# A change to a kernel

A Trainium2 kernel in raw Bass. Each change is traced through the code before it is run; then its result is given, and at the end why.

## The inputs

From the reference program:

~~~python
kernel_name = 'mk_adaln_d1_jaxref_r8_19a4df'
~~~

The reference program's inputs, by name, type and shape:

~~~text
L0_attn_x: float32 [16, 256, 128]
L0_attn_Wq: float32 [128, 128]
L0_attn_Wk: float32 [128, 128]
L0_attn_Wv: float32 [128, 128]
L0_attn_Wo: float32 [128, 128]
L0_ffn_gate_w: float32 [8, 128]
L0_ffn_we_gate: float32 [8, 128, 128]
L0_ffn_we_up: float32 [8, 128, 128]
L0_ffn_we_down: float32 [8, 128, 128]
L0_ffn_ws_gate: float32 [256, 128]
L0_ffn_ws_up: float32 [256, 128]
L0_ffn_ws_down: float32 [128, 256]
L0_c: float32 [16, 128]
L0_wmod: float32 [128, 768]
~~~

## The kernel

This version passes the check below. Parts that the changes do not touch are left out, as marked.

~~~python
from contextlib import ExitStack
import numpy as np
import concourse.bass as bass
from concourse import mybir
F32 = mybir.dt.float32
F32R = mybir.dt.float32r
BF16 = mybir.dt.bfloat16
ALU = mybir.AluOpType
ACT = mybir.ActivationFunctionType
AX_X = mybir.AxisListType.X
P = 128
B, S, D = 16, 256, 128
NT = S // P
H, DK = 16, 8
NA, NG = 4, 4
E, I = 8, 128
NSH = 2
NX = NSH + E
CAP = -(-5 * B * S * 2 // (4 * E))
W = 32
KS = 3 * NG * DK
KM = KS + 2 * NG
NR = 12
NU = 6
NP = 5
NL = 2
NQ = 3
NV = 4
T = 2 * NT
G = B // 2
N = T * P
NH = 4
EPS = 1e-5
NEG = -1e30
SCALE = float(DK) ** -0.5
EULER = 2.718281828459045
ATTENTION_PERIOD, FEED_PERIOD = 16.0, 23.6
ONCE = {
    "act": """
        clear_v.0 -30.31, load_down 4.61, clear_k.1 10.83, clear_v.3 23.55, clear_v.2 25.89,
        get_first 26.03, clear_v.1 28.87, clear_k.2 29.00, w_load.0 45.73, w_high.0 73.90, w_load.1 112.27,
        w_high.1 116.32, w_load.2 122.83, w_high.2 128.44, w_load.3 135.50, w_high.3 143.45,
        w_load.4 165.34, w_high.4 185.69""",
    "dve": """
        gate_sizes 31.91""",
    "pool": """
        feed_constants -11.02, own_rows 10.94, ones_v.0 14.67, ones_rows 18.17, mask_rows 26.26,
        ones_v.2 37.81, ones_v.3 46.40, ones_v.1 46.94, clear_late 47.26, w_low.0 120.03, w_low.1 128.37,
        w_low.2 141.35, w_low.3 164.91, w_low.4 224.80""",
    "sp": """
        put_ones.0 -106.23, put_ones.1 3.38, put_gates 3.43, load_gates 19.33, put_ones.2 19.43""",
}
ATTENTION = {
    "pe": """
        x_turn 0.00, qk.0 3.36, qk.1 6.24, v 10.03, max.0 28.13, max.1 28.38, max.2 29.00, max.3 30.13,
        max.4 31.21, max.5 32.49, max.6 32.90, max.7 35.12, max.8 35.95, max.9 36.82, max.10 40.52,
        max.11 40.75, m_turn 44.08, exp.0 49.21, exp.1 49.85, exp.2 51.71, exp.3 52.61, exp.4 53.60,
        exp.5 55.34, exp.6 57.25, exp.7 58.03, exp.8 59.69, exp.9 59.79, values.0 60.45, values.1 60.45,
        exp.10 61.11, exp.11 63.13, values.2 64.71, values.3 64.72, values.4 66.30, o_turn 70.12,
        on_turn 73.04, wo 74.13""",
    "act": """
        h1 0.00, h1_high 0.95, hi 11.15, v_copy 12.93, m_copy 44.19, late_act.1 49.01, aexp.0 50.95,
        aexp.1 51.10, aexp.2 51.66, aexp.3 52.04, aexp.4 54.74, aexp.5 55.61, late_act.0 56.04,
        aexp.6 56.66, aexp.7 56.78, aexp.8 60.27, aexp.9 60.53, aexp.10 60.99, aexp.11 61.83, o_copy 67.23,
        on_copy 72.45""",
    "dve": """
        stats 0.00, norm 13.84, h1_low 17.07, rope.0 24.42, rope.1 28.58, dmax.0 46.11, dmax.1 46.19,
        dmax.2 47.66, dmax.3 47.71, dmax.4 47.91, dmax.5 48.75, dmax.6 49.71, dmax.7 55.07, dmax.8 56.56,
        dmax.9 57.52, dmax.10 61.08, dmax.11 61.24, neg 61.40, onorm 89.90, gated 93.68""",
    "pool": """
        rstd 0.00, add 22.38, lo 26.16, late_pool.2 63.19, late_pool.3 63.51, mask.0 66.77, mask.1 69.53,
        mask.2 70.64, mask.3 72.62, mask.4 74.75, mask.5 75.20, x1 95.74""",
    "sp": """
        put 0.00, get_q 0.74, get_k 3.23, get_late 20.93, m_put 25.10""",
}
FEED = {
    "pe": """
        x2_turn 276.66, logits 280.20, counts 290.81, comb_turn 295.93, gu.0 303.78, gu.1 303.91,
        gu.2 308.70, gu.3 311.03, down.0 312.14, down.1 313.07, gu.4 313.46, down.2 314.14, gu.5 314.50,
        gu.6 317.18, down.3 318.00, gu.7 320.87, gu.8 322.31, down.4 322.85, gu.9 323.76, down.5 326.18,
        down.6 327.02, down.7 327.13, down.8 327.77, down.9 332.21, y_turn 340.99""",
    "act": """
        h2 277.02, h2hi 287.89, silu.0 304.82, silu.1 305.25, silu.2 307.37, silu.3 312.57, silu.4 314.50,
        silu.5 315.37, silu.6 315.64, silu.7 318.62, silu.8 319.85, silu.9 325.36, y_copy 333.93""",
    "dve": """
        stats2 285.93, norm2 292.66, route.0 298.98, route.1 304.76, route.2 313.53, comb_copy 316.52,
# ... lines 87 to 94 left out
def stages_of(engine):
    due = []
    for plan, period, count in ((ONCE, 0.0, 1), (ATTENTION, ATTENTION_PERIOD, B), (FEED, FEED_PERIOD, G)):
        for entry in filter(None, plan.get(engine, "").split(",")):
            stage, time = entry.split()
            due += [(float(time) + period * n, stage, n) for n in range(count)]
    return [(stage, n) for _, stage, n in sorted(due)]
def pieces(i):
    return [slice(0, S), slice(S, N)] if i == G - 1 else [slice(0, N)]
def run(engine, stages, early=()):
    for stage, n in stages_of(engine):
        name, _, k = stage.partition(".")
        if (name, n) in early:
            continue
        if k:
            stages[name](n, int(k))
        else:
            stages[name](n)
def max_round(r):
    return (r // 3, 2 * (r % 3), 2) if r % 3 < 2 else (r // 3, 0, NG)
def exp_round(r):
    return r // 2, range(2 * (r % 2), 2 * (r % 2) + 2)
def block_kernel(nc, x, wqkv, wo, gate_w, wgu, wd, c, wmod, rope, out):
    gate_rows = nc.dram_tensor("gate_rows", [B, D], F32, kind="Internal").ap()
    qk_rows = nc.dram_tensor("qk_rows", [B, P, 4, S], F32, kind="Internal").ap()
    comb_rows = nc.dram_tensor("comb_rows", [G, T * E * P], F32, kind="Internal").ap()
    with ExitStack() as ctx:
        def sb(name, shape, dt=F32):
            return ctx.enter_context(nc.sbuf_tensor(name, shape, dt))
        def ps(name):
            return ctx.enter_context(nc.psum_tensor(name, [P, 512], F32))
        def sem(name):
            return ctx.enter_context(nc.semaphore(name))
# ... lines 128 to 150 left out
        mod = sb("mod", [P, B, 4])
        gb_raw = sb("gb_raw", [P, B])
        gb_neg = sb("gb_neg", [P, B])
        gb_sign = sb("gb_sign", [P, B])
        gb = sb("gb", [P, B])
        x_all = sb("x_all", [P, B * NT, D])
        gates_ends = sb("gates_ends", [P, B // 2, D])
        gates_mid = sb("gates_mid", [P, B // 2, D], F32R)
        st1 = sb("st1", [P, NT, 6])
        mv1 = sb("mv1", [P, NT, 2])
        ve1 = sb("ve1", [P, NT])
        rstd1 = sb("rstd1", [P, NT])
        xn1 = sb("xn1", [P, NT, D])
        h1T = sb("h1T", [P, S])
        h1_hi = sb("h1_hi", [P, S], F32R)
        h1_lo = sb("h1_lo", [P, S], F32R)
        turned = sb("turned", [P, 2, 2, S])
        qk = sb("qk", [P, 2, S])
        hilo = sb("hilo", [P, 2, 2, S], F32R)
        v_ones = [sb(f"v_ones{n}", [P, NT, H, W]) for n in range(NV)]
        q_all = [sb(f"q_all{n}", [P, NA, S], F32R) for n in range(NQ)]
        k_apart = [sb(f"k_apart{n}", [P, NA, NG, S], F32R) for n in range(NQ)]
        q_late = [sb(f"q_late{n}", [P, NA, NG, P], F32R) for n in range(NL)]
        k_late = [sb(f"k_late{n}", [P, NA, P], F32R) for n in range(NQ)]
        own_parts = sb("own_parts", [P, NA, NG])
# ... lines 176 to 213 left out
        on, onT = wqkv_sb[:, 0:2 * D].rearrange("p (c d) -> p c d", d=DK), wturn_sb
# ... lines 215 to 218 left out
        silu = halves(turned[:, :, :, :].rearrange("p j o q -> p (j o q)"))
        hid = halves(flat_v[(B - 4) % NV]) + halves(flat_v[(B - 3) % NV])
# ... lines 221 to 231 left out
        setup_pool, setup_dve, ident_ready, mask_ready, wturn_ready = (
            sem("setup_pool"), sem("setup_dve"), sem("ident_ready"), sem("mask_ready"), sem("wturn_ready"))
        k_clear, v_clear, v_ready_ones, ones_put = ([sem(f"{n}{p}") for p in range(count)] for n, count in
                                                    (("k_clear", NQ), ("v_clear", NV), ("v_ready_ones", NV),
                                                     ("ones_put", NQ)))
        zeros_made = sem("zeros_made")
        ones_made, rope_spread, rope_turned, rope_ready = (
            sem("ones_made"), sem("rope_spread"), sem("rope_turned"), sem("rope_ready"))
        w_hi_done, w_lo_done = sem("w_hi_done"), sem("w_lo_done")
        wqk_hi_done, wqk_lo_done, h1_hi_done, h1_lo_done = (
            sem("wqk_hi_done"), sem("wqk_lo_done"), sem("h1_hi_done"), sem("h1_lo_done"))
        w_loaded, route_consts = sem("w_loaded"), sem("route_consts")
        ln1_stats, ln1_mv, ln1_var, ln1_rstd, xn1_ready = (
            sem("ln1_stats"), sem("ln1_mv"), sem("ln1_var"), sem("ln1_rstd"), sem("xn1_ready"))
        xT1_ready, h1_copied, qk_ready, v_ready = sem("xT1_ready"), sem("h1_copied"), sem("qk_ready"), sem("v_ready")
        roped, v_copied, qk_added, hi_done, lo_done = (
            sem("roped"), sem("v_copied"), sem("qk_added"), sem("hi_done"), sem("lo_done"))
        hi_stored, lo_stored = sem("hi_stored"), sem("lo_stored")
        q_loaded, k_loaded = ([sem(f"{n}{p}") for p in range(NQ)] for n in ("q_loaded", "k_loaded"))
        late_clear, late_loaded = ([sem(f"{n}{p}") for p in range(NQ)] for n in ("late_clear", "late_loaded"))
        own_steps, own_made, late_even, late_odd = sem("own_steps"), sem("own_made"), sem("late_even"), sem("late_odd")
        max_scores, max_taken, max_hi, max_lo = sem("max_scores"), sem("max_taken"), sem("max_hi"), sem("max_lo")
        max_turned, max_copied, max_put = sem("max_turned"), sem("max_copied"), sem("max_put")
        exp_scores, exp_done, exp_masked, pv_done = (
            sem("exp_scores"), sem("exp_done"), sem("exp_masked"), sem("pv_done"))
# ... lines 257 to 274 left out
        def comb_all(i):
            return k_apart[(i + B - NQ) % NQ]
        RANKS, COMBS = 10, 7
        PARTS = NX * 2 * I // N
# ... lines 279 to 281 left out
        def _(sp):
            sp.dma_start(c_sb, c).then_inc(c_loaded, 16)
            sp.dma_start(x_all[:, 0:NT, :], x[0].rearrange("(t p) d -> p t d", p=P)).then_inc(x_first, 16)
            sp.dma_start(wmod_sb[:, :], wmod).then_inc(wmod_loaded, 16)
            for dst, src in ((wqkv_sb[:, :], wqkv),
# ... lines 287 to 290 left out
            tiles = x.rearrange("b (t p) d -> p (b t) d", p=P)
            sp.dma_start(x_all[:, NT:4 * NT, :], tiles[:, NT:4 * NT, :]).then_inc(x_early, 16)
            sp.dma_start(x_all[:, 4 * NT:, :], tiles[:, 4 * NT:, :]).then_inc(x_rest, 16)
            def put_gates(_):
                sp.wait_ge(gates_computed, 1)
                sp.dma_start(gate_rows, gate_mag).then_inc(gates_written, 16)
            def put_ones(_, n):
                sp.wait_ge(ones_made, 1)
                sp.wait_ge(k_clear[n], 1)
                sp.dma_start(k_apart[n][KS:KM, :, :, :].rearrange("r a g q -> r a (g q)").bitcast(F32),
                             max_ones.unsqueeze(1).to_broadcast([2 * NG, NA, NG * S])).then_inc(ones_put[n], 16)
            def load_gates(_):
                sp.wait_ge(gates_written, 16)
                for dst, first in ((gates_ends[:, 0:B // 4, :], 0), (gates_mid[:, :, :].bitcast(F32), B // 4),
                                   (gates_ends[:, B // 4:, :], 3 * B // 4)):
                    rows = gate_rows[first:first + dst.shape[1]].rearrange("b d -> (b d)")
                    sp.dma_start(dst.rearrange("p b d -> p (b d)"), rows.unsqueeze(0).to_broadcast([P, rows.shape[0]])
                                 ).then_inc(gates_loaded, 16)
            def put(b):
                for s, made, stored in ((0, hi_done, hi_stored), (1, lo_done, lo_stored)):
                    sp.wait_ge(made, b + 1)
                    sp.dma_start(qk_rows[b, :, 2 * s:2 * s + 2, :], hilo[:, s, :, :].bitcast(F32)).then_inc(stored, 16)
            def rows_of(b, lo, j):
                return qk_rows[b].rearrange("(a r) (s j) q -> r a s j q", a=NA, s=2)[:, :, lo, j, :]
            def get_q(b):
                if b >= NQ:
                    sp.wait_ge(exp_scores, NR * (b - NQ + 1))
                if b == 0:
                    return
                for slot, lo in enumerate((0, 0, 1)):
                    if slot % 2 == 0:
                        sp.wait_ge(lo_stored if lo else hi_stored, 16 * (b + 1))
                    sp.dma_start(q_all[b % NQ][W * slot:W * slot + W, :, :].bitcast(F32), rows_of(b, lo, 0)
                                 ).then_inc(q_loaded[b % NQ], 16)
            def get_k(b):
                if b < NQ:
                    sp.wait_ge(k_clear[b], 1)
                else:
                    sp.wait_ge(exp_scores, NR * (b - NQ + 1))
                for slot, lo in enumerate((0, 1, 0) if b else (0, 1)):
                    sp.wait_ge(lo_stored if lo else hi_stored, 16 * (b + 1))
                    for g in range(NG):
                        at = W * slot + DK * g
                        sp.dma_start(k_apart[b % NQ][at:at + DK, :, g, :].bitcast(F32),
                                     rows_of(b, lo, 1)[DK * g:DK * g + DK]).then_inc(k_loaded[b % NQ], 16)
            def m_put(b):
                sp.wait_ge(max_copied, b + 1)
                for a in range(NA):
                    sp.dma_start(q_all[b % NQ][KS:KM, a, :].bitcast(F32), mT[2 * NG * a:2 * NG * (a + 1), :]
                                 ).then_inc(max_put, 16)
            def get_late(b):
                sp.wait_ge(hi_stored, 16 * (b + 1))
                sp.wait_ge(lo_stored, 16 * (b + 1))
                if b < NQ:
                    sp.wait_ge(late_clear[b], 1)
                else:
                    sp.wait_ge(exp_scores, NR * (b - NQ + 1))
                for slot, lo in enumerate((0, 1, 0)):
                    sp.dma_start(k_late[b % NQ][W * slot:W * slot + W, :, :].bitcast(F32), rows_of(b, lo, 1)[:, :, P:S]
                                 ).then_inc(late_loaded[b % NQ], 16)
            def comb_put(i):
                sp.wait_ge(comb_copied, i + 1)
                sp.dma_start(comb_rows[i].rearrange("(r p) -> r p", p=P), combT[:, :]).then_inc(comb_stored, 16)
            def spread(i):
                sp.wait_ge(comb_stored, 16 * (i + 1))
                if i < NQ:
                    sp.wait_ge(exp_scores, NR * (B - NQ + i + 1))
                else:
                    sp.wait_ge(hid_weighed, E * (i - NQ + 1))
                sp.dma_start(comb_all(i)[:, :, :, :].rearrange("p a g q -> p (a g q)").bitcast(F32),
                             comb_rows[i].unsqueeze(0).to_broadcast([P, T * E * P])
                             ).then_inc(comb_spread[i % NQ], 16)
            def store(i):
                for j, cols in enumerate(pieces(i)):
                    tiles = slice(T * i + cols.start // P, T * i + cols.stop // P)
                    sp.wait_ge(out_ready, i + j + 1)
                    sp.dma_start(out.rearrange("b (t p) d -> p (b t) d", p=P)[:, tiles, :], x_all[:, tiles, :]
                                 ).then_inc(out_stored, 16)
# ... lines 369 to 372 left out
        def _(pool):
            g = nc.gpsimd
            n = 0
            def link(ins):
                nonlocal n
                n += 1
                ins.then_inc(setup_pool, 1)
                pool.wait_ge(setup_pool, n)
            def variance_power(b, mv, ve, rstd, ready, added, done):
                pool.wait_ge(ready, b + 1)
                g.tensor_scalar(ve[:, :], mv[:, :, 1], EPS, None, ALU.add).then_inc(added, 1)
                pool.wait_ge(added, b + 1)
                g.tensor_tensor(rstd[:, :], ve[:, :], minus_half[:, 0:ve.shape[1]], ALU.pow).then_inc(done, 1)
            def rstd_of(b):
                if b > 0:
                    pool.wait_ge(xn1_ready, NT * b)
                variance_power(b, mv1, ve1, rstd1, ln1_mv, ln1_var, ln1_rstd)
            link(g.memset(ident[:, :], 0.0))
            link(g.affine_select(out=ident[:, :], in_=ident[:, :], compare_op=ALU.not_equal, fill=1.0,
                                 base=0, pattern=[[-1, P]], channel_multiplier=1))
            g.tensor_copy(ident_b[:, :], ident[:, :]).then_inc(ident_ready, 1)
            link(g.memset(minus_half[:, :], -0.5))
            rstd_of(0)
            def mask_rows(_):
                link(g.memset(mask_q[:, :, :], 0.0))
                g.affine_select(out=mask_q[:, :, :], in_=mask_q[:, :, :], compare_op=ALU.is_ge, fill=NEG, base=0,
                                pattern=[[0, NA], [-1, P]], channel_multiplier=1).then_inc(mask_ready, 1)
            def clear_late(_):
                for n in range(NQ):
                    g.memset(k_late[n][:, :, :].bitcast(F32), 1.0).then_inc(late_clear[n], 1)
# ... lines 403 to 415 left out
            def late_by_pool(b, g2):
                pool.wait_ge(max_put, 16 * NA * (b + 1))
                pool.wait_ge(q_loaded[b % NQ], 16 * 3 * (b // NQ + 1))
                if b == 0:
                    pool.wait_ge(own_made, 1)
                if b >= NL:
                    pool.wait_ge(exp_scores, NR * (b - NL + 1))
                g.tensor_scalar(q_late[b % NL][0:KM, :, g2, :], q_all[b % NQ][0:KM, :, P:S].bitcast(F32),
                                own[0:KM, g2:g2 + 1], 1.0, ALU.mult, ALU.mult).then_inc(late_odd, 1)
            def ones_v(_, n):
                pool.wait_ge(v_clear[n], 1)
                pair = v_ones[n][:, :, :, :].rearrange("p t (c o) w -> p t c o w", o=2)
                for o in range(2):
                    for t in range(NT):
                        g.memset(pair[:, t, :, o, 16 * o + DK:16 * o + 2 * DK], 1.0).then_inc(v_ready_ones[n], 1)
            def ones_rows(_):
                ones = max_ones.rearrange("r (g q) -> r g q", g=NG)
                link(g.memset(ones, 1.0))
                link(g.affine_select(out=ones, in_=ones, compare_op=ALU.is_ge, fill=0.0,
                                     base=0, pattern=[[-2, NG], [0, S]], channel_multiplier=1))
                g.affine_select(out=ones, in_=ones, compare_op=ALU.is_ge, fill=0.0,
                                base=1, pattern=[[2, NG], [0, S]], channel_multiplier=-1).then_inc(ones_made, 1)
            def feed_constants(_):
                link(g.memset(before_b[:, :], 1.0))
                g.affine_select(out=before_b[:, :], in_=before_b[:, :], compare_op=ALU.is_gt, fill=0.0, base=0,
                                pattern=[[1, P]], channel_multiplier=-1).then_inc(route_consts, 1)
                g.memset(ones_b[:, :], 1.0).then_inc(route_consts, 1)
                link(g.memset(past[:, :, :], 0.0))
                link(g.memset(euler[:, :, :], EULER))
                for e in range(E):
                    g.memset(favour[:, e:e + 1], float(E - e)).then_inc(route_consts, 1)
            def add(b):
                pool.wait_ge(roped, 2 * (b + 1))
                if b > 0:
                    pool.wait_ge(hi_done, b)
                    pool.wait_ge(lo_done, b)
                g.tensor_tensor(qk[:, :, :], turned[:, :, 0, :], turned[:, :, 1, :], ALU.add).then_inc(qk_added, 1)
            def lo(b):
                pool.wait_ge(hi_done, b + 1)
                if b > 0:
                    pool.wait_ge(lo_stored, 16 * b)
                g.tensor_tensor(hilo[:, 1, :, :], qk[:, :, :], hilo[:, 0, :, :].bitcast(F32),
                                ALU.subtract).then_inc(lo_done, 1)
            def mask(b, u):
                v = (probs[u][:, :].rearrange("p (a q) -> p a q", a=NA)[:, :, 0:P] if u < NG else
                     probs[u][:, :].rearrange("p (a q) -> p a q", q=P))
                pool.wait_ge(exp_done, NR * b + 2 * u + 2)
                g.affine_select(out=v, in_=v, compare_op=ALU.is_ge, fill=0.0, base=0,
                                pattern=[[0, NA if u < NG else 2 * NA], [1, P]],
                                channel_multiplier=-1).then_inc(exp_masked, 1)
            def x1(b):
                pool.wait_ge(gated_ready, b + 1)
                tiles = x_all[:, NT * b:NT * b + NT, :]
                g.tensor_tensor(tiles, gated[:, :, :], tiles, ALU.add).then_inc(x1_ready, 1)
            def w_low(_, part):
                pool.wait_ge(w_hi_done, part + 1)
                g.tensor_tensor(wgu_lo[:, columns(part)], h2T,
                                wgu_hi[:, columns(part)].bitcast(F32), ALU.subtract).then_inc(w_lo_done, 1)
            def rstd2_of(i):
                if i > 0:
                    pool.wait_ge(xn2_ready, T * i)
                variance_power(i, mv2, ve2, rstd2, ln2_mv, ln2_var, ln2_rstd)
            def rexp(i):
                pool.wait_ge(ldif_done, i + 1)
                if i > 0:
                    pool.wait_ge(comb_steps, COMBS * i)
                g.tensor_tensor(ex[:, :, :], euler[:, :, :], ldif[:, :, :], ALU.pow).then_inc(route_exp, 1)
            def cum(i):
                if i > 0:
                    pool.wait_ge(counts_ready, i)
                    g.tensor_copy(past[:, 0, :], past[:, T, :]).then_inc(past_steps, 1)
                    pool.wait_ge(past_steps, (T + 1) * i)
                pool.wait_ge(sel_ready, i + 1)
                for t in range(T):
                    g.tensor_tensor(past[:, t + 1, :], past[:, t, :], sel_b[:, t, :], ALU.add
                                    ).then_inc(past_steps, 1)
                    pool.wait_ge(past_steps, (T + 1) * i + t + 1)
            def weigh(i, k):
                if k == NSH:
                    pool.wait_ge(comb_spread[i % NQ], 16 * (i // NQ + 1))
                pool.wait_ge(hid_ready, NX * i + k + 1)
                h = hid[(NX * i + k) % NH].rearrange("i (t p) -> i t p", t=T)
                w = comb_all(i)[:, :, :, :].rearrange("i a g q -> i (a g q)").bitcast(F32)
                g.tensor_tensor(h, h, w.rearrange("i (t e p) -> i e t p", t=T, e=E)[:, k - NSH],
                                ALU.mult).then_inc(hid_weighed, 1)
            run("pool", {"w_low": w_low, "mask_rows": mask_rows, "ones_rows": ones_rows, "clear_late": clear_late, "own_rows": own_rows,
                         "late_pool": late_by_pool, "ones_v": ones_v,
# ... lines 503 to 505 left out
        def _(act):
            s = nc.scalar
            act.wait_ge(c_loaded, 16)
            s.activation(c_th, c_sb, ACT.Tanh, scale=0.5).then_inc(c_tanh, 1)
            act.wait_ge(zeros_made, 1)
            def clear_k(_, n):
                s.activation(k_apart[n][:, :, :, :].rearrange("p a g q -> p (a g) q"),
                             zeros.unsqueeze(1).to_broadcast([P, NA * NG, S]), ACT.Copy).then_inc(k_clear[n], 1)
            def clear_v(_, n):
                s.activation(v_ones[n][:, :, :, :].rearrange("p t (c h) w -> p (t c) (h w)", h=DK),
                             zeros.unsqueeze(1).to_broadcast([P, NT * H // DK, S]), ACT.Copy).then_inc(v_clear[n], 1)
            clear_k(0, 0)
            act.wait_ge(qkv_loaded, 16 * 2)
            s.activation(wqk_hi[:, 0, :], wqkv_sb[:, 0:2 * D], ACT.Copy).then_inc(wqk_hi_done, 1)
            act.wait_ge(wturn_ready, 2)
            s.activation(wqk_hi[:, 1, :], wturn_sb[:, :], ACT.Copy).then_inc(wqk_hi_done, 1)
            def modulated(dst, src, b, which):
                return s.activation(dst, src, ACT.Identity, scale=mod[:, b, which:which + 1],
                                    bias=mod[:, b, which + 1:which + 2])
            def h1(b):
                if b == 0:
                    act.wait_ge(mod_stored, 1)
                else:
                    act.wait_ge(v_ready, b)
                    act.wait_ge(h1_lo_done, b)
                act.wait_ge(xT1_ready, b + 1)
                modulated(h1T[:, :], ps_a[:, 0:S], b, 0).then_inc(h1_copied, 1)
            def h1_high(b):
                act.wait_ge(h1_copied, b + 1)
                if b > 0:
                    act.wait_ge(qk_ready, 2 * b)
                s.activation(h1_hi[:, :], h1T[:, :], ACT.Copy).then_inc(h1_hi_done, 1)
            def v_copy(b):
                act.wait_ge(v_ready, b + 1)
                act.wait_ge(v_ready_ones[b % NV], 2 * NT)
                if b >= NV:
                    act.wait_ge(pv_done, NP * (b - NV + 1))
                val = ps_b[:, 0:S].rearrange("p (t c o d) -> p t c o d", t=NT, o=2, d=DK)
                vo = v_ones[b % NV][:, :, :, :].rearrange("p t (c o) w -> p t c o w", o=2)
                for o in range(2):
                    s.activation(vo[:, :, :, o, 16 * o:16 * o + DK], val[:, :, :, o, :], ACT.Copy
                                 ).then_inc(v_copied, 1)
            def hi(b):
                act.wait_ge(qk_added, b + 1)
                if b > 0:
                    act.wait_ge(hi_stored, 16 * b)
                s.activation(hilo[:, 0, :, :], qk[:, :, :], ACT.Copy).then_inc(hi_done, 1)
            def get_first(_):
                rows = qk_rows[0].rearrange("(a r) (s j) q -> r a s j q", a=NA, s=2)
                for slot, lo in enumerate((0, 0, 1)):
                    act.wait_ge(lo_stored if lo else hi_stored, 16)
                    s.dma_start(q_all[0][W * slot:W * slot + W, :, :].bitcast(F32), rows[:, :, lo, 0, :]
                                ).then_inc(q_loaded[0], 16)
                for g in range(NG):
                    at = 2 * W + DK * g
                    s.dma_start(k_apart[0][at:at + DK, :, g, :].bitcast(F32), rows[DK * g:DK * g + DK, :, 0, 1, :]
                                ).then_inc(k_loaded[0], 16)
            def m_copy(b):
                act.wait_ge(max_turned, b + 1)
                if b > 0:
                    act.wait_ge(max_put, 16 * NA * b)
                s.activation(mT[:, :], ps_t[0:2 * H, 0:S], ACT.Copy).then_inc(max_copied, 1)
            def exp(b, r):
                u, half = r // 2, r % 2
                act.wait_ge(exp_scores, NR * b + r + 1)
                if b > 0 and half == 0:
                    act.wait_ge(pv_done, NP * (b - 1) + min(u, NP - 1) + 1)
                elif half == 0 and u == NU - 1:
                    for n in range(NQ):
                        act.wait_ge(ones_put[n], 16)
                s.activation(probs[u][:, 512 * half:512 * half + 512], ps_s[2 + r % 2][:, :], ACT.Exp,
                             scale=SCALE).then_inc(exp_done, 1)
            def late_by_act(b, g):
                act.wait_ge(max_put, 16 * NA * (b + 1))
                act.wait_ge(q_loaded[b % NQ], 16 * 3 * (b // NQ + 1))
                if b == 0:
                    act.wait_ge(own_made, 1)
                if b >= NL:
                    act.wait_ge(exp_scores, NR * (b - NL + 1))
                s.activation(q_late[b % NL][0:KM, :, g, :], q_all[b % NQ][0:KM, :, P:S].bitcast(F32), ACT.Copy,
                             scale=own[0:KM, g:g + 1]).then_inc(late_even, 1)
            def o_copy(b):
                act.wait_ge(pv_done, NP * (b + 1))
                if b > 0:
                    act.wait_ge(o_turned, b)
                s.activation(oT[:, :, :].rearrange("p j q -> p (j q)"), ps_o[:, :], ACT.Copy).then_inc(o_copied, 1)
            def on_copy(b):
                act.wait_ge(on_turned, b + 1)
                if b > 0:
                    act.wait_ge(wo_ready, b)
                s.activation(onT[:, :], ps_t[:, 0:S], ACT.Copy).then_inc(on_copied, 1)
            def load_down(_):
                s.dma_start(wd_sb[:, :], wd).then_inc(ffn_loaded, 16)
            def w_load(_, part):
                if part:
                    act.wait_ge(w_lo_done, part)
                else:
                    act.wait_ge(mod_ready, 1)
                s.dma_start(h2T, wgu[:, columns(part)]).then_inc(w_loaded, 16)
            def w_high(_, part):
                act.wait_ge(w_loaded, 16 * (part + 1))
                s.activation(wgu_hi[:, columns(part)], h2T, ACT.Copy).then_inc(w_hi_done, 1)
            def h2(i):
                act.wait_ge(xT2_ready, i + 1)
                if i > 0:
                    act.wait_ge(h2_lo_done, i)
                    act.wait_ge(logits_ready, i)
                else:
                    act.wait_ge(w_lo_done, PARTS)
                for j in range(2):
                    modulated(h2T[:, S * j:S * j + S], ps_a[:, S * j:S * j + S], 2 * i + j, 2
                              ).then_inc(h2_copied, 1)
            def h2_high(i):
                act.wait_ge(h2_copied, 2 * (i + 1))
                if i >= 2:
                    act.wait_ge(up_ready, NX * (i - 1))
                elif i == 1:
                    act.wait_ge(gated_ready, 3 * B // 4)
                else:
                    act.wait_ge(hi_stored, 16 * B)
                    act.wait_ge(lo_stored, 16 * B)
                s.activation(h2_hi[i % 2][:, :], h2T[:, :], ACT.Copy).then_inc(h2_hi_done, 1)
            def silu_of(i, k):
                act.wait_ge(gate_ready, NX * i + k + 1)
                if NX * i + k >= 2:
                    act.wait_ge(hid_ready, NX * i + k - 1)
                else:
                    act.wait_ge(qk_added, B)
                s.activation(silu[k % 2], ps_s[2 * (k % 2)][:, :], ACT.Silu).then_inc(silu_done, 1)
            def y_copy(i):
                act.wait_ge(down_done, NX * (i + 1))
                if i > 0:
                    act.wait_ge(y_turned, i)
                else:
                    act.wait_ge(pv_done, NP * (B - 1))
                    act.wait_ge(gb_computed, 1)
                for j in range(2):
                    y = ps_b[:, S * j:S * j + S]
                    if i == G - 1:
                        act.wait_ge(down_done, NX * (i + 1) + j)
                        y = (ps_b, ps_o)[j][:, 0:S]
                    s.activation(gy[:, S * j:S * j + S], y, ACT.Copy,
                                 scale=gb[:, 2 * i + j:2 * i + j + 1]).then_inc(y_copied, 1)
            run("act", {"clear_k": clear_k, "clear_v": clear_v, "load_down": load_down, "get_first": get_first, "w_load": w_load, "w_high": w_high, "h1": h1, "h1_high": h1_high, "v_copy": v_copy, "hi": hi, "m_copy": m_copy, "aexp": exp, "late_act": late_by_act, "o_copy": o_copy,
                        "on_copy": on_copy, "h2": h2, "h2hi": h2_high, "silu": silu_of, "y_copy": y_copy})
        @block.vector
        def _(dve):
            v = nc.vector
            n = 0
            def link(ins):
                nonlocal n
                n += 1
                ins.then_inc(setup_dve, 1)
                dve.wait_ge(setup_dve, n)
            def layer_stats(b, count, first, st, mv, stats, done):
                for t in range(count):
                    v.bn_stats(st[:, t, :], x_all[:, first + t, :]).then_inc(stats, 1)
                dve.wait_ge(stats, count * (b + 1))
                for t in range(count):
                    ins = v.bn_aggr(mv[:, t, :], st[:, t, :])
                ins.then_inc(done, 1)
            def normalised(count, first, mv, rstd, dst, done):
                for t in range(count):
                    v.tensor_scalar(dst[:, t, :], x_all[:, first + t, :], mv[:, t, 0:1], rstd[:, t:t + 1],
                                    ALU.subtract, ALU.mult).then_inc(done, 1)
            def stats(b):
                if b == 0:
                    dve.wait_ge(x_first, 16)
                else:
                    dve.wait_ge(x_early if b < 4 else x_rest, 16)
                    dve.wait_ge(xn1_ready, NT * b)
                    dve.wait_ge(ln1_rstd, b)
                layer_stats(b, NT, NT * b, st1, mv1, ln1_stats, ln1_mv)
            def norm(b):
                dve.wait_ge(ln1_rstd, b + 1)
                if b > 0:
                    dve.wait_ge(xT1_ready, b)
                normalised(NT, NT * b, mv1, rstd1, xn1, xn1_ready)
            def magnitude(raw, minus, sign, out_, done):
                link(v.tensor_scalar(sign, raw, 0.0, 2.0, ALU.is_ge, ALU.mult))
                link(v.tensor_scalar(minus, raw, -1.0, None, ALU.mult))
                link(v.tensor_tensor(raw, minus, raw, ALU.max))
                link(v.tensor_scalar(raw, raw, 0.25, None, ALU.max))
                v.scalar_tensor_tensor(out_, sign, -1.0, raw, ALU.add, ALU.mult).then_inc(done, 1)
            v.memset(zeros, 0.0).then_inc(zeros_made, 1)
            dve.wait_ge(c_tanh, 1)
            link(v.tensor_scalar(c_th, c_th, 1.0, 0.5, ALU.add, ALU.mult))
            v.tensor_tensor(c_silu, c_th, c_sb, ALU.mult).then_inc(c_done, 1)
            stats(0)
            dve.wait_ge(cT_ready, 1)
            v.tensor_copy(cT[:, :], ps_o[:, 0:B]).then_inc(cT_copied, 1)
            norm(0)
            dve.wait_ge(qkv_loaded, 16 * 2)
            pairs = wqkv_sb[:, 0:2 * D].rearrange("p (n o) -> p n o", o=2)
            swapped = wturn_sb[:, :].rearrange("p (n o) -> p n o", o=2)
            for o in range(2):
                v.tensor_copy(swapped[:, :, o], pairs[:, :, 1 - o]).then_inc(wturn_ready, 1)
            for t in range(NT):
                for j in range(2):
                    v.tensor_copy(rope_rep[:, j, t, :, :], rope_sb[:, t, j, :].unsqueeze(1).to_broadcast([P, H, DK])
                                  ).then_inc(rope_spread, 1)
            dve.wait_ge(mod_ready, 1)
            mv = ps_o[:, 0:4 * B].rearrange("p (k b) -> p b k", b=B)
            for k in range(4):
# ... lines 710 to 721 left out
            dve.wait_ge(rope_ready, 1)
            def h1_low(b):
                dve.wait_ge(h1_hi_done, b + 1)
                if b > 0:
                    dve.wait_ge(qk_ready, 2 * b)
                v.tensor_tensor(h1_lo[:, :], h1T[:, :], h1_hi[:, :].bitcast(F32), ALU.subtract).then_inc(h1_lo_done, 1)
            def gate_sizes(_):
                dve.wait_ge(mod_stored, 2)
                magnitude(gate_raw, gate_neg, gate_sign, gate_mag, gates_computed)
                magnitude(gb_raw[:, :], gb_neg[:, :], gb_sign[:, :], gb[:, :], gb_computed)
            def rope_turn(b, j):
                bank = (ps_b, ps_a)[j]
                dve.wait_ge(qk_ready, 2 * b + j + 1)
                if b > 0:
                    dve.wait_ge(qk_added, b)
                else:
                    dve.wait_ge(rope_turned, 1)
                v.tensor_tensor(turned[:, j, :, :], bank[:, :].rearrange("p (o q) -> p o q", o=2), rope_tab[:, :, :],
                                ALU.mult).then_inc(roped, 1)
            def row_max(b, r):
                a, head, heads = max_round(r)
                dve.wait_ge(max_scores, NR * b + r + 1)
                if b > 0 and r == 0:
                    dve.wait_ge(max_lo, b)
                v.reduce_max(mx[:, 1 if heads == 2 else 0, NG * a + head:NG * a + head + heads],
                             ps_s[r % 2][:, :].rearrange("p (g q) -> p g q", g=heads), AX_X).then_inc(max_taken, 1)
            def neg(b):
                if b > 0:
                    dve.wait_ge(max_turned, b)
                dve.wait_ge(max_taken, NR * (b + 1))
                v.tensor_scalar(neg_mx[:, :, :, 0], mx[:, :, :], -1.0, None, ALU.mult).then_inc(max_hi, 1)
                dve.wait_ge(max_hi, b + 1)
                v.scalar_tensor_tensor(neg_mx[:, :, :, 1], mx[:, :, :], -1.0, neg_mx[:, :, :, 0].bitcast(F32),
                                       ALU.mult, ALU.subtract).then_inc(max_lo, 1)
            def onorm(b):
                dve.wait_ge(o_turned, b + 1)
                if b > 0:
                    dve.wait_ge(on_turned, b)
                o = ps_t[:, :].rearrange("p (c w) -> p c w", w=2 * DK)
                v.reciprocal(rden[:, :], o[:, :, DK]).then_inc(den_rec, 1)
                dve.wait_ge(den_rec, b + 1)
                v.tensor_tensor(on[:, :, :], o[:, :, 0:DK], rden[:, :].unsqueeze(2).to_broadcast([P, NT * H, DK]),
                                ALU.mult).then_inc(on_ready, 1)
            def gate_of(b):
                if B // 4 <= b < 3 * B // 4:
                    return gates_mid[:, b - B // 4, :].bitcast(F32)
                return gates_ends[:, b if b < B // 4 else b - B // 2, :]
            def gated_of(b):
                if b == 0:
                    dve.wait_ge(gates_loaded, 16 * 3)
                else:
                    dve.wait_ge(x1_ready, b)
                dve.wait_ge(wo_ready, b + 1)
                v.tensor_tensor(gated[:, :, :], ps_t[:, 0:S].rearrange("p (t d) -> p t d", t=NT),
                                gate_of(b).unsqueeze(1).to_broadcast([P, NT, D]), ALU.mult
                                ).then_inc(gated_ready, 1)
            def stats2(i):
                dve.wait_ge(x1_ready, 2 * i + 2)
                if i > 0:
                    dve.wait_ge(xn2_ready, T * i)
                    dve.wait_ge(ln2_rstd, i)
                layer_stats(i, T, T * i, st2, mv2, ln2_stats, ln2_mv)
            def norm2(i):
                dve.wait_ge(ln2_rstd, i + 1)
                if i > 0:
                    dve.wait_ge(xT2_ready, i)
                else:
                    dve.wait_ge(w_lo_done, PARTS)
                normalised(T, T * i, mv2, rstd2, xn2, xn2_ready)
            def route(i, k):
                (route_logits, route_ranks, route_weights)[k](i)
            wide = lambda t: t[:, :].unsqueeze(2).to_broadcast([P, T, E])
            def route_logits(i):
                dve.wait_ge(logits_ready, i + 1)
                if i > 0:
                    dve.wait_ge(route_exp, i)
                lg = ps_a[:, 0:T * E].rearrange("p (t e) -> p t e", t=T)
                v.reduce_max(lmax[:, :], lg, AX_X).then_inc(lmax_done, 1)
                dve.wait_ge(lmax_done, i + 1)
                v.tensor_tensor(ldif[:, :, :], lg, wide(lmax), ALU.subtract).then_inc(ldif_done, 1)
            def route_ranks(i):
                step = RANKS * i
                def then(ins):
                    nonlocal step
                    step += 1
                    ins.then_inc(rank_steps, 1)
                    dve.wait_ge(rank_steps, step)
# ... lines 809 to 825 left out
            def route_weights(i):
                step = COMBS * i
                dve.wait_ge(route_exp, i + 1)
                dve.wait_ge(rank_steps, RANKS * (i + 1))
                v.tensor_tensor(esel[:, :, :], ex[:, :, :], sel[:, :, :], ALU.mult).then_inc(comb_steps, 1)
                v.reduce_sum(esum[:, :], ex[:, :, :], AX_X).then_inc(comb_steps, 1)
                dve.wait_ge(comb_steps, step + 2)
# ... lines 833 to 843 left out
                if i > 0:
                    dve.wait_ge(comb_turned, i)
                v.tensor_tensor(comb[:, :, :], ekeep[:, :, :], wide(wrec), ALU.mult).then_inc(comb_steps, 1)
            def comb_copy(i):
                dve.wait_ge(comb_turned, i + 1)
                if i > 0:
                    dve.wait_ge(comb_stored, 16 * i)
                v.tensor_copy(combT[:, :], ps_a[0:T * E, P:2 * P]).then_inc(comb_copied, 1)
            def h2_low(i):
                dve.wait_ge(h2_hi_done, i + 1)
                if i >= 2:
                    dve.wait_ge(up_ready, NX * (i - 1))
                v.tensor_tensor(h2_lo[i % 2][:, :], h2T[:, :], h2_hi[i % 2][:, :].bitcast(F32), ALU.subtract
                                ).then_inc(h2_lo_done, 1)
            def hidden(i, k):
                dve.wait_ge(silu_done, NX * i + k + 1)
                dve.wait_ge(up_ready, NX * i + k + 1)
                if NX * i + k >= NH:
                    dve.wait_ge(down_done, NX * i + k - NH + 1)
                else:
                    dve.wait_ge(pv_done, NP * (B - 2))
                v.tensor_tensor(hid[(NX * i + k) % NH], silu[k % 2], ps_s[2 * (k % 2) + 1][:, :],
                                ALU.mult).then_inc(hid_ready, 1)
            def final(i):
                for j, cols in enumerate(pieces(i)):
                    dve.wait_ge(y_turned, i + j + 1)
                    tiles = x_all[:, T * i + cols.start // P:T * i + cols.stop // P, :]
                    turned_y = (ps_t, ps_a)[j][:, 0:cols.stop - cols.start]
                    v.tensor_tensor(tiles, turned_y.rearrange("p (t d) -> p t d", d=D), tiles, ALU.add
                                    ).then_inc(out_ready, 1)
            run("dve", {"gate_sizes": gate_sizes, "h1_low": h1_low, "stats": stats, "norm": norm, "rope": rope_turn, "dmax": row_max, "neg": neg,
                        "onorm": onorm, "gated": gated_of, "stats2": stats2, "norm2": norm2, "route": route,
                        "comb_copy": comb_copy, "h2lo": h2_low, "hid": hidden, "final": final}, {("stats", 0), ("norm", 0)})
        @block.tensor
        def _(pe):
            mm = nc.tensor.matmul
            tr = nc.tensor.transpose
            pe.wait_ge(c_done, 1)
            pe.wait_ge(ident_ready, 1)
            tr(ps_o[:, 0:B], c_silu, ident[0:B, 0:B]).then_inc(cT_ready, 1)
            def x_turn(b):
                pe.wait_ge(xn1_ready, NT * (b + 1))
                if b > 0:
                    pe.wait_ge(roped, 2 * b)
                for t in range(NT):
                    ins = tr(ps_a[:, t * P:t * P + P], xn1[:, t, :], ident[:, :])
                ins.then_inc(xT1_ready, 1)
            pe.wait_ge(cT_copied, 1)
            pe.wait_ge(wmod_loaded, 16)
# ... lines 893 to 902 left out
            def split_product(dst, w_hi, w_lo, x_hi, x_lo):
                mm(dst, w_hi, x_hi, start=True, stop=False)
                mm(dst, w_hi, x_lo, start=False, stop=False)
                return mm(dst, w_lo, x_hi, start=False, stop=True)
            def gu_product(bank, i, c0):
                return split_product(bank[:, :], wgu_hi[:, c0:c0 + I], wgu_lo[:, c0:c0 + I],
                                     h2_hi[i % 2][:, :], h2_lo[i % 2][:, :])
# ... lines 910 to 920 left out
            def v_project(b):
                pe.wait_ge(roped, 2 * b + 1)
                for t in range(NT):
                    ins = mm(ps_b[:, t * D:t * D + D], h1T[:, t * P:t * P + P], wqkv_sb[:, 2 * D:3 * D],
                             start=True, stop=True)
                ins.then_inc(v_ready, 1)
            def keep_busy(bank, count):
                for _ in range(count):
                    mm(bank[:, :], ident_b[:, :], ident_b[:, :].unsqueeze(1).to_broadcast([P, NG, P]), start=True,
                       stop=True)
# ... lines 931 to 953 left out
            def m_turn(b):
                pe.wait_ge(max_lo, b + 1)
                if b > 1:
                    pe.wait_ge(gated_ready, b - 1)
                if b > 0:
                    pe.wait_ge(max_copied, b)
                for t in range(NT):
                    ins = tr(ps_t[0:2 * H, t * P:t * P + P],
                             neg_mx[:, t, :, :].rearrange("p h o -> p (h o)").bitcast(F32), ident[:, :])
                ins.then_inc(max_turned, 1)
# ... lines 964 to 1005 left out
            def o_turn(b):
                pe.wait_ge(o_copied, b + 1)
                if b > 0:
                    pe.wait_ge(gated_ready, b)
                pe.wait_ge(max_copied, min(b + 2, B))
                for t in range(NT):
                    for j in range(2):
                        at = (2 * t + j) * P
                        ins = tr(ps_t[:, at:at + P], oT[:, j, t * P:t * P + P], ident[:, :])
                ins.then_inc(o_turned, 1)
            def on_turn(b):
                pe.wait_ge(on_ready, b + 1)
                for t in range(NT):
                    ins = tr(ps_t[:, t * P:t * P + P],
                             on[:, t * H:t * H + H, :].rearrange("p c d -> p (c d)"), ident[:, :])
                ins.then_inc(on_turned, 1)
            def project(b):
                pe.wait_ge(on_copied, b + 1)
                if b == 0:
                    pe.wait_ge(weights_loaded, 16 * 2)
                for t in range(NT):
                    ins = mm(ps_t[:, t * P:t * P + P], onT[:, t * P:t * P + P], wo_sb[:, :], start=True, stop=True)
                ins.then_inc(wo_ready, 1)
            def x2_turn(i):
                pe.wait_ge(xn2_ready, T * (i + 1))
                if i == 0:
                    pe.wait_ge(roped, 2 * B)
                else:
                    pe.wait_ge(comb_copied, i)
                for t in range(T):
                    ins = tr(ps_a[:, t * P:t * P + P], xn2[:, t, :], ident[:, :])
                ins.then_inc(xT2_ready, 1)
            def logits(i):
                pe.wait_ge(h2_copied, 2 * (i + 1))
                for t in range(T):
                    ins = mm(ps_a[:, t * E:t * E + E], h2T[:, t * P:t * P + P], gw_sb[:, :],
                             start=True, stop=True)
                ins.then_inc(logits_ready, 1)
            def counts(i):
                pe.wait_ge(past_steps, (T + 1) * i + T)
                if i == 0:
                    pe.wait_ge(route_consts, 2)
                at = ps_a[:, T * E:2 * T * E]
                mm(at, before_b[:, :], sel_b[:, :, :].rearrange("p t e -> p (t e)"), start=True, stop=False)
                mm(at, ones_b[:, :], past[:, 0:T, :].rearrange("p t e -> p (t e)"), start=False, stop=True
                   ).then_inc(counts_ready, 1)
            def comb_turn(i):
                pe.wait_ge(comb_steps, COMBS * (i + 1))
                tr(ps_a[0:T * E, P:2 * P], comb[:, :, :].rearrange("p t e -> p (t e)"), ident[:, :]
                   ).then_inc(comb_turned, 1)
# ... lines 1056 to 1104 left out
def kernel(L0_attn_x, L0_attn_Wq, L0_attn_Wk, L0_attn_Wv, L0_attn_Wo, L0_ffn_gate_w, L0_ffn_we_gate,
# ... lines 1106 to 1111 left out
    sign = np.tile(np.array([-1.0, 1.0], np.float32), DK // 2)
    rope = np.stack([np.repeat(np.cos(theta), 2, axis=-1), np.repeat(np.sin(theta), 2, axis=-1) * sign],
                    axis=1).astype(np.float32)
# ... lines 1115 to 1127 left out
    ins = [nc.dram_tensor(k, a.shape, F32, kind="ExternalInput").ap() for k, a in arrays.items()]
    out = nc.dram_tensor("out_0", (B, S, D), F32, kind="ExternalOutput").ap()
# ... lines 1130 to 1132 left out
~~~

## The check

Each version is built for the chip and then run in the instruction-level simulator with its race detector on. The run must end, and the outputs must be finite and agree with the reference within bounds. A version can fail by a data race, a semaphore race, a deadlock, NaN or inf, wrong values, a read of memory that it has not written, or a refusal by the build. The simulator fills memory that was never written with NaN and refuses most reads of bytes that still belong to an earlier tile.

## Change 1, to the kernel above

~~~diff
--- before.py
+++ after.py
@@ -59,12 +59,12 @@
         exp.10 61.11, exp.11 63.13, values.2 64.71, values.3 64.72, values.4 66.30, o_turn 70.12,
         on_turn 73.04, wo 74.13""",
     "act": """
-        h1 0.00, h1_high 0.95, hi 11.15, v_copy 12.93, m_copy 44.19, late_act.1 49.01, aexp.0 50.95,
+        norm -7.60, h1 0.00, h1_high 0.95, hi 11.15, v_copy 12.93, m_copy 44.19, late_act.1 49.01, aexp.0 50.95,
         aexp.1 51.10, aexp.2 51.66, aexp.3 52.04, aexp.4 54.74, aexp.5 55.61, late_act.0 56.04,
         aexp.6 56.66, aexp.7 56.78, aexp.8 60.27, aexp.9 60.53, aexp.10 60.99, aexp.11 61.83, o_copy 67.23,
         on_copy 72.45""",
     "dve": """
-        stats 0.00, norm 13.84, h1_low 17.07, rope.0 24.42, rope.1 28.58, dmax.0 46.11, dmax.1 46.19,
+        stats 0.00, h1_low 17.07, rope.0 24.42, rope.1 28.58, dmax.0 46.11, dmax.1 46.19,
         dmax.2 47.66, dmax.3 47.71, dmax.4 47.91, dmax.5 48.75, dmax.6 49.71, dmax.7 55.07, dmax.8 56.56,
         dmax.9 57.52, dmax.10 61.08, dmax.11 61.24, neg 61.40, onorm 89.90, gated 93.68""",
     "pool": """
@@ -160,6 +160,7 @@
         mv1 = sb("mv1", [P, NT, 2])
         ve1 = sb("ve1", [P, NT])
         rstd1 = sb("rstd1", [P, NT])
+        shift1 = sb("shift1", [P, NT])
         xn1 = sb("xn1", [P, NT, D])
         h1T = sb("h1T", [P, S])
         h1_hi = sb("h1_hi", [P, S], F32R)
@@ -241,6 +242,7 @@
         wqk_hi_done, wqk_lo_done, h1_hi_done, h1_lo_done = (
             sem("wqk_hi_done"), sem("wqk_lo_done"), sem("h1_hi_done"), sem("h1_lo_done"))
         w_loaded, route_consts = sem("w_loaded"), sem("route_consts")
+        ln1_shift = sem("ln1_shift")
         ln1_stats, ln1_mv, ln1_var, ln1_rstd, xn1_ready = (
             sem("ln1_stats"), sem("ln1_mv"), sem("ln1_var"), sem("ln1_rstd"), sem("xn1_ready"))
         xT1_ready, h1_copied, qk_ready, v_ready = sem("xT1_ready"), sem("h1_copied"), sem("qk_ready"), sem("v_ready")
@@ -387,6 +389,8 @@
                 if b > 0:
                     pool.wait_ge(xn1_ready, NT * b)
                 variance_power(b, mv1, ve1, rstd1, ln1_mv, ln1_var, ln1_rstd)
+                pool.wait_ge(ln1_rstd, b + 1)
+                g.scalar_tensor_tensor(shift1[:, :], mv1[:, :, 0], -1.0, rstd1[:, :], ALU.mult, ALU.mult).then_inc(ln1_shift, 1)
             link(g.memset(ident[:, :], 0.0))
             link(g.affine_select(out=ident[:, :], in_=ident[:, :], compare_op=ALU.not_equal, fill=1.0,
                                  base=0, pattern=[[-1, P]], channel_multiplier=1))
@@ -522,6 +526,12 @@
             def modulated(dst, src, b, which):
                 return s.activation(dst, src, ACT.Identity, scale=mod[:, b, which:which + 1],
                                     bias=mod[:, b, which + 1:which + 2])
+            def norm(b):
+                act.wait_ge(ln1_shift, b + 1)
+                act.wait_ge(xT1_ready, b)
+                for t in range(NT):
+                    s.activation(xn1[:, t, :], x_all[:, NT * b + t, :], ACT.Identity, scale=rstd1[:, t:t + 1],
+                                 bias=shift1[:, t:t + 1]).then_inc(xn1_ready, 1)
             def h1(b):
                 if b == 0:
                     act.wait_ge(mod_stored, 1)
@@ -646,8 +656,8 @@
                         y = (ps_b, ps_o)[j][:, 0:S]
                     s.activation(gy[:, S * j:S * j + S], y, ACT.Copy,
                                  scale=gb[:, 2 * i + j:2 * i + j + 1]).then_inc(y_copied, 1)
-            run("act", {"clear_k": clear_k, "clear_v": clear_v, "load_down": load_down, "get_first": get_first, "w_load": w_load, "w_high": w_high, "h1": h1, "h1_high": h1_high, "v_copy": v_copy, "hi": hi, "m_copy": m_copy, "aexp": exp, "late_act": late_by_act, "o_copy": o_copy,
-                        "on_copy": on_copy, "h2": h2, "h2hi": h2_high, "silu": silu_of, "y_copy": y_copy})
+            run("act", {"norm": norm, "clear_k": clear_k, "clear_v": clear_v, "load_down": load_down, "get_first": get_first, "w_load": w_load, "w_high": w_high, "h1": h1, "h1_high": h1_high, "v_copy": v_copy, "hi": hi, "m_copy": m_copy, "aexp": exp, "late_act": late_by_act, "o_copy": o_copy,
+                        "on_copy": on_copy, "h2": h2, "h2hi": h2_high, "silu": silu_of, "y_copy": y_copy}, {("norm", 0)})
         @block.vector
         def _(dve):
             v = nc.vector
@@ -676,11 +686,9 @@
                     dve.wait_ge(xn1_ready, NT * b)
                     dve.wait_ge(ln1_rstd, b)
                 layer_stats(b, NT, NT * b, st1, mv1, ln1_stats, ln1_mv)
-            def norm(b):
-                dve.wait_ge(ln1_rstd, b + 1)
-                if b > 0:
-                    dve.wait_ge(xT1_ready, b)
-                normalised(NT, NT * b, mv1, rstd1, xn1, xn1_ready)
+            def norm_first():
+                dve.wait_ge(ln1_rstd, 1)
+                normalised(NT, 0, mv1, rstd1, xn1, xn1_ready)
             def magnitude(raw, minus, sign, out_, done):
                 link(v.tensor_scalar(sign, raw, 0.0, 2.0, ALU.is_ge, ALU.mult))
                 link(v.tensor_scalar(minus, raw, -1.0, None, ALU.mult))
@@ -694,7 +702,7 @@
             stats(0)
             dve.wait_ge(cT_ready, 1)
             v.tensor_copy(cT[:, :], ps_o[:, 0:B]).then_inc(cT_copied, 1)
-            norm(0)
+            norm_first()
             dve.wait_ge(qkv_loaded, 16 * 2)
             pairs = wqkv_sb[:, 0:2 * D].rearrange("p (n o) -> p n o", o=2)
             swapped = wturn_sb[:, :].rearrange("p (n o) -> p n o", o=2)
@@ -871,9 +879,9 @@
                     turned_y = (ps_t, ps_a)[j][:, 0:cols.stop - cols.start]
                     v.tensor_tensor(tiles, turned_y.rearrange("p (t d) -> p t d", d=D), tiles, ALU.add
                                     ).then_inc(out_ready, 1)
-            run("dve", {"gate_sizes": gate_sizes, "h1_low": h1_low, "stats": stats, "norm": norm, "rope": rope_turn, "dmax": row_max, "neg": neg,
+            run("dve", {"gate_sizes": gate_sizes, "h1_low": h1_low, "stats": stats, "rope": rope_turn, "dmax": row_max, "neg": neg,
                         "onorm": onorm, "gated": gated_of, "stats2": stats2, "norm2": norm2, "route": route,
-                        "comb_copy": comb_copy, "h2lo": h2_low, "hid": hidden, "final": final}, {("stats", 0), ("norm", 0)})
+                        "comb_copy": comb_copy, "h2lo": h2_low, "hid": hidden, "final": final}, {("stats", 0)})
         @block.tensor
         def _(pe):
             mm = nc.tensor.matmul
~~~

### Trace

1. The hunks in order.
- ACT gains `norm -7.60`. DVE loses `norm 13.84`.
- `shift1` is new, [P, NT] fp32, 8 bytes per partition.
- `ln1_shift` is a new semaphore.
- Pool's `rstd_of` gains a wait on `ln1_rstd` and a `scalar_tensor_tensor` that reads `mv1[:, :, 0]` and `rstd1` and writes `shift1`.
- ACT gains `norm(b)`, which reads `x_all`, `rstd1`, `shift1`, writes `xn1` and increments `xn1_ready`.
- The ACT run list gains norm and skips ("norm", 0).
- DVE's `norm` becomes `norm_first()`, which waits on `ln1_rstd` 1 only.
- The DVE run list drops norm.

2. Arithmetic and operands. `shift1` = (mean * -1) * rstd, and Identity gives x*rstd + shift, the same normalisation up to rounding. `rstd1[:, t:t + 1]` and `shift1[:, t:t + 1]` are [P, 1] SBUF pointers, which ACTIVATE takes. The Pool operation has only SBUF operands, so the ban on PSUM for GpSimd is not touched. The Trainium skill does not say whether this opcode runs on Pool; nothing printed refuses it. Growth is 8 bytes.

3. Does ACT read `x_all` before it is loaded? `norm(1)` waits `ln1_shift` 2, which follows Pool's wait on `ln1_mv` 2. DVE's `stats(1)` raised that after `x_early` 16, and its `bn_stats` reads the same tiles. For b = 4, `stats(4)` waits `x_rest`. The later writer of tile b is `x1(b)`, behind `gated_ready`, which is downstream of `xT1_ready` and thus of `xn1_ready`. The chain closes this.

4. Does `xn1` get overwritten early? `norm(1)` waits `xT1_ready` 1, so the transposes of b = 0 are done. For b = 15 it waits 15. The line `act.wait_ge(xT1_ready, b)` closes it.

5. Two engines now raise `xn1_ready`. DVE raises it to 2 in `norm_first`. ACT's first increments need `ln1_shift` 2, from Pool's `rstd_of(1)`, which starts with `pool.wait_ge(xn1_ready, NT * b)`, a wait for 2. DVE's pair therefore comes before any ACT increment. The last value is 32, all from ACT after the first two. No threshold can be met by a different mixture.

6. Does the new ACT place deadlock? ACT order: h1(0) 0, h1_high(0) 0.95, load_down 4.61, norm(1) 8.40, clear_k.1 10.83, hi(0) 11.15. Norm(1) needs Pool rstd(1) at 16.00. Before it Pool runs feed_constants, own_rows (left out) and ones_v.0, whose `v_clear[0]` comes from ACT at -30.31. It also needs DVE stats(1), behind DVE setup and `xn1_ready` 2. None of the printed ones needs ACT past norm(1).

7. A second trip: norm(2) at 24.40 needs rstd(2) at 32.00. Pool first runs add(0), which needs rope.0 and rope.1 of item 0, and lo(0), which needs hi(0) from ACT at 11.15, already issued. DVE stats(2) needs `xn1_ready` 4 from norm(1). Norm(3) at 40.40 needs rstd(3) at 48.00. Before that Pool's ones_v stages need clear_v at 23.55 to 28.87, and lo(1) needs hi(1) at 27.15. All precede norm(3) on ACT.

8. A middle trip, relative to 16b: ACT norm is at -7.60, Pool rstd and DVE stats at 0. Pool has mask.5(b-5) at -4.80, needing aexp.11(b-5) at -18.17. It has late_pool(b-4) at -0.81, needing m_copy(b-4) at -19.81, and lo(b-2) at -5.84, needing hi(b-2) at -20.85. It has x1(b-6) at -0.26, needing gated at -2.32 and ultimately on_copy at -23.55. DVE's dmax rounds of b-3 up to .4 need PE scores near -16.79, behind exp.11(b-5), which needs ACT work near -19.47. All of this ACT work precedes norm. The last norm, n = 15 at 232.40, follows w_high.4 at 185.69 and precedes feed work. No printed cycle appears.

9. Reuse of `rstd1` and `shift1`. `rstd_of(2)` waits `xn1_ready` 4, so ACT's norm(1), which reads both, is complete. `rstd_of(1)` waits 2, so DVE's read of `rstd1` is complete, and Pool's own shift(0) read is covered by Pool's wait on `ln1_var` before the pow, which a later Pool `tensor_scalar` raises. The RAW inside Pool has `pool.wait_ge(ln1_rstd, b + 1)`.

10. Reuse of `mv1`, which has a new reader, Pool's shift. DVE's `stats(b)` writes it through `v.bn_aggr(mv[:, t, :], st[:, t, :])`. For b = 2, `dve.wait_ge(xn1_ready, NT * b)` waits 4, raised by ACT's norm(1) after `ln1_shift` 2, so shift(1) has read `mv1`. That case is ordered.

11. For b = 1 the same wait is for 2, and those increments come from `norm_first`, which waits only `dve.wait_ge(ln1_rstd, 1)`. The other wait is `dve.wait_ge(ln1_rstd, b)`, for 1, raised by the pow and not by the shift. Pool waits on that same value before issuing shift(0). After the pow, then, Pool's read of `mv1[:, :, 0]` and DVE's norm_first, setup and stats(1) run on separate branches.

12. Does anything else join the branches before stats(1) at 16.00? The DVE setup waits printed are `cT_ready`, `qkv_loaded`, `mod_ready`, `rope_ready`. `cT_ready` comes from PE after Pool's `ident_ready`, which precedes `rstd_of(0)`. The `qkv_loaded` and `x_early` increments are DMAs with no Pool wait. The raisers of `mod_ready` and `rope_ready`, and part of DVE setup, are left out; their names point to PE products of DVE and DMA data. In the plan, DVE's first stage that depends on later Pool work is after stats(1). No visible wait on `ln1_shift` exists outside ACT, and ACT's first one is norm(1), which itself depends on stats(1).

13. The read in shift(0) and the `bn_aggr` writes of stats(1) touch the same bytes of `mv1` without an order. The long DVE setup would usually leave the right value, but engines are ordered only by semaphores, so a detector of happens-before reports the pair.

14. Forecast: semaphore counts, deadlock, values and other buffers close. The fault met first is the write-after-read race on `mv1` between Pool's shift(0) and DVE's stats(1). The remaining doubt is a left-out setup wait that happens to join the two.

Verdict before the run: it fails with a data race (chance of passing: 13 in 100).

### Result

The version was refused by the build.

~~~text
ValueError: I-730: Engine Pool is invalid for TensorScalarPtr instruction. Must be DVE. A scalar_tensor_tensor runs only on the Vector engine (DVE), and the compiler refuses the program. Use nc.vector.scalar_tensor_tensor
  line 1138, in kernel: block_kernel(nc, *ins, out)
  line 374, in block_kernel: @block.gpsimd
  line 399, in _: rstd_of(0)
  line 393, in rstd_of: g.scalar_tensor_tensor(shift1[:, :], mv1[:, :, 0], -1.0, rstd1[:, :], ALU.mult, ALU.mult).then_inc(ln1_shift, 1)
~~~

## Trying a fix

The build refuses the `g.scalar_tensor_tensor` that change 1 added to `rstd_of`: I-730 says it runs only on DVE, and it is reached from `rstd_of(0)`. Step 2 had left the opcode open. `shift1` must still receive mean * rstd * -1. `late_by_pool` already runs a Pool `tensor_scalar` with a [P, 1] pointer and an immediate, so one such operation per tile keeps the work on Pool. `ln1_shift` then rises by NT per item, and ACT must wait for NT * (b + 1). No other printed Pool line uses the refused opcode. Behind it lies the `mv1` race of steps 11 to 13: `stats(1)` waits only for the pow. It has to wait for the shift, which itself follows the pow.

~~~diff
--- before.py
+++ after.py
@@ -391,5 +391,7 @@
                 variance_power(b, mv1, ve1, rstd1, ln1_mv, ln1_var, ln1_rstd)
                 pool.wait_ge(ln1_rstd, b + 1)
-                g.scalar_tensor_tensor(shift1[:, :], mv1[:, :, 0], -1.0, rstd1[:, :], ALU.mult, ALU.mult).then_inc(ln1_shift, 1)
+                for t in range(NT):
+                    g.tensor_scalar(shift1[:, t:t + 1], mv1[:, t, 0:1], rstd1[:, t:t + 1], -1.0,
+                                    ALU.mult, ALU.mult).then_inc(ln1_shift, 1)
             link(g.memset(ident[:, :], 0.0))
             link(g.affine_select(out=ident[:, :], in_=ident[:, :], compare_op=ALU.not_equal, fill=1.0,
@@ -528,5 +530,5 @@
                                     bias=mod[:, b, which + 1:which + 2])
             def norm(b):
-                act.wait_ge(ln1_shift, b + 1)
+                act.wait_ge(ln1_shift, NT * (b + 1))
                 act.wait_ge(xT1_ready, b)
                 for t in range(NT):
@@ -685,5 +687,5 @@
                     dve.wait_ge(x_early if b < 4 else x_rest, 16)
                     dve.wait_ge(xn1_ready, NT * b)
-                    dve.wait_ge(ln1_rstd, b)
+                    dve.wait_ge(ln1_shift, NT * b)
                 layer_stats(b, NT, NT * b, st1, mv1, ln1_stats, ln1_mv)
             def norm_first():
~~~

The opcode now has a precedent on Pool. The counts are 2 per item: `norm(1)` waits for 4 and `stats(1)` for 2, both reachable because Pool issues the shifts right after the pow. The new DVE wait orders both reads of `mv1` before `bn_aggr` and, through `ln1_mv`, before the next pow. No buffer or semaphore is added. The remaining risk is a cycle or an alias in left-out lines that the refusal hid. Chance of passing: 80 in 100.

The patched version passed the check.

The run confirms that the patched version builds and passes; it was not run on a chip. The two `tensor_scalar` operations take the place of the refused instruction and keep the shift on Pool. "`stats(1)` waits only for the pow" is false: it also waits for `x_early` and `xn1_ready`. The DVE wait was not tested alone, and it holds back `bn_stats` too, though `bn_aggr` is the writer of `mv1`.

## Why change 1 failed

The message gives the deciding rule: a `scalar_tensor_tensor` is accepted on the Vector engine alone. No count or schedule enters into it, since the first call of `rstd_of` is enough. Before the change, the printed Pool arithmetic kept to `tensor_scalar` and `tensor_tensor`, and DVE did the normalisation, so the kernel never met the rule on Pool.

On a chip. The build refuses this version, so no program exists and nothing reaches a chip.

The trace in hindsight. Step 2 went wrong. It closed the question of the opcode with "nothing printed refuses it", on the absence of a rule. The printed code gave grounds for suspicion, not proof: every printed `scalar_tensor_tensor` of the original kernel is `v.scalar_tensor_tensor` in the DVE block, and the new line was the only printed one on `g`. A refusal by the build comes before any race. Step 14 repeated the omission by naming the left-out setup waits as the only doubt, and its claim that the race on `mv1` is the fault met first is false.

Steps 10 to 13 named a possible second fault, `mv1` read by shift(0) against the `bn_aggr` of stats(1). The printed waits support it, but no run showed it, and a left-out wait could still join the two. The patched version orders the pair with `dve.wait_ge(ln1_shift, NT * b)`. The list of printed DVE setup waits in step 12 is incomplete: it leaves out `dve.wait_ge(c_tanh, 1)`, which stands before `stats(0)` and so cannot join the two branches.

To carry over. When a change puts an instruction kind on an engine where the kernel has not used it, settle whether that engine accepts it before tracing semaphores; on Pool a `scalar_tensor_tensor` is refused, while the `tensor_tensor` and `tensor_scalar` operations of this kernel build.
